# A change to a kernel

A Trainium2 kernel in Tile for eight cores. Each change is traced through the code before it is run; then its result is given, and at the end why.

## The inputs

From the reference program:

~~~python
kernel_name = 'mk_sandwich_d1_jaxref_r4_a0256f'
_drawn_inputs = setup_float32
def setup_float32(seed: int=0):
    np.random.seed(seed)
    _w = jnp.asarray
    def _L0_attn_setup():
        import jax, jax.numpy as jnp
        import numpy as np
        B, T, HID = (16, 128, 256)
        NH, NKV, D = (8, 4, 128)
        THETA = 10000.0
        def _rotate_half(x):
            x1, x2 = (x[..., :x.shape[-1] // 2], x[..., x.shape[-1] // 2:])
            return jnp.concatenate((-x2, x1), axis=-1)
        key = jax.random.key(0)
        k0, k1, k2, k3, k4 = jax.random.split(key, 5)
        s = 0.02
        return {'hidden_states': jax.random.normal(k0, (B, T, HID), dtype=jnp.float32), 'Wq': s * jax.random.normal(k1, (HID, NH * D), dtype=jnp.float32), 'Wk': s * jax.random.normal(k2, (HID, NKV * D), dtype=jnp.float32), 'Wv': s * jax.random.normal(k3, (HID, NKV * D), dtype=jnp.float32), 'Wo': s * jax.random.normal(k4, (NH * D, HID), dtype=jnp.float32)}
    _L0_attn_in = _L0_attn_setup()
    def _L0_ffn_setup():
        import jax, jax.numpy as jnp
        import numpy as np
        N_EXPERTS = 8
        TOP_K = 2
        D_MODEL = 256
        HIDDEN = 1024
        ROUTED_H = 256
        BATCH, SEQ = (2, 1024)
        key = jax.random.key(0)
        ks = jax.random.split(key, 8)
        std = 0.02
        return {'x': jax.random.normal(ks[0], (BATCH, SEQ, D_MODEL), dtype=jnp.float32), 'w12': std * jax.random.normal(ks[1], (N_EXPERTS, 2 * ROUTED_H, D_MODEL), dtype=jnp.float32), 'w3': std * jax.random.normal(ks[2], (N_EXPERTS, D_MODEL, ROUTED_H), dtype=jnp.float32), 'shared_w1': std * jax.random.normal(ks[3], (HIDDEN, D_MODEL), dtype=jnp.float32), 'shared_w2': std * jax.random.normal(ks[4], (HIDDEN, D_MODEL), dtype=jnp.float32), 'shared_w3': std * jax.random.normal(ks[5], (D_MODEL, HIDDEN), dtype=jnp.float32), 'router_w': std * jax.random.normal(ks[6], (N_EXPERTS, D_MODEL), dtype=jnp.float32), 'expert_bias': jnp.zeros((N_EXPERTS,), dtype=jnp.float32)}
    _L0_ffn_in = _L0_ffn_setup()
    _d = {'L0_attn_hidden_states': _L0_attn_in['hidden_states'], 'L0_attn_Wq': _L0_attn_in['Wq'], 'L0_attn_Wk': _L0_attn_in['Wk'], 'L0_attn_Wv': _L0_attn_in['Wv'], 'L0_attn_Wo': _L0_attn_in['Wo'], 'L0_ffn_w12': _L0_ffn_in['w12'], 'L0_ffn_w3': _L0_ffn_in['w3'], 'L0_ffn_shared_w1': _L0_ffn_in['shared_w1'], 'L0_ffn_shared_w2': _L0_ffn_in['shared_w2'], 'L0_ffn_shared_w3': _L0_ffn_in['shared_w3'], 'L0_ffn_router_w': _L0_ffn_in['router_w'], 'L0_ffn_expert_bias': _L0_ffn_in['expert_bias']}
    _x0 = _d['L0_attn_hidden_states']
    _d['L0_attn_hidden_states'] = jax.random.normal(jax.random.fold_in(jax.random.key(0), 1), (16, 512, 256), dtype=_x0.dtype)
    del _x0
    return _d
def setup_float32(seed=0):
    import zlib
    import numpy as np
    out = dict(_drawn_inputs(seed))
    spreads = {'L0_ffn_expert_bias': (0.0, 0.1)}
    factors = {}
    for name, (base, spread) in spreads.items():
        noise = np.random.default_rng([zlib.crc32(name.encode()), seed]).standard_normal(out[name].shape)
        drawn = base * np.exp(spread * noise) if base else spread * noise
        out[name] = jnp.asarray(drawn.astype(out[name].dtype))
    for name, factor in factors.items():
        out[name] = (out[name] * factor).astype(out[name].dtype)
    return out
def setup_inputs():
    return {k: jnp.asarray(v).astype(jnp.bfloat16) for k, v in setup_float32(0).items()}
~~~

## The kernel

This version passes the check below. Parts that the changes do not touch are left out, as marked.

~~~python
from contextlib import ExitStack
import numpy as np
import ml_dtypes
import concourse.bass as bass
from concourse import mybir
from concourse.libnrt import PhysicalAddress, logical_to_physical_core_id
from concourse.replica_groups import get_dma_mask_from_physical
BF = mybir.dt.bfloat16
F = mybir.dt.float32
I32 = mybir.dt.int32
U32 = mybir.dt.uint32
ALU = mybir.AluOpType
ACT = mybir.ActivationFunctionType
ET = mybir.EngineType
AX = mybir.AxisListType
EPS = 1e-5
NH, NKV, T, HID, E = 8, 4, 512, 256, 8
SCALE = 1.0 / float(np.sqrt(128.0))
NT = 15
BAD_AT = 8191.5
def input_shard_spec():
    return {"L0_attn_hidden_states": (("core_a", "core_b", "hbm"), None, None)}
def bf16(a):
    return np.ascontiguousarray(a).astype(ml_dtypes.bfloat16)
def rope_tables():
    d = np.arange(64, dtype=np.float64) * 2.0 / 128.0
    inv = 1.0 / 10000.0**d
    ang = np.outer(inv, np.arange(T, dtype=np.float64))
    cos, sin = np.cos(ang), np.sin(ang)
    return np.stack([bf16(np.concatenate([cos, cos], 0)), bf16(np.concatenate([-sin, sin], 0))], 1)
def small_consts():
    return np.concatenate([bf16(np.eye(128)), bf16(np.triu(np.ones((128, 128)), 1)), bf16(np.ones((128, 128)))], 1)
def route_consts():
    row = np.concatenate([np.arange(8.0), np.arange(4) * 128.0, np.tril(np.ones((8, 8)), -1).ravel(), np.arange(15.0), [0.0]])
    return np.tile(row.astype(np.float32), (128, 1))
def kernel(tc, ins, outs):
# ... lines 37 to 42 left out
    XS = [nc.dram_tensor(f"xslots{b}", [NT * 128, 256], BF) for b in range(2)]
    YS = [nc.dram_tensor(f"yslots{b}", [NT * 128, 256], BF) for b in range(2)]
    es = ExitStack()
    with es:
        W = es.enter_context(tc.sbuf_pool(name="w", bufs=1))
        A = es.enter_context(tc.sbuf_pool(name="act", bufs=1))
        P = es.enter_context(tc.psum_pool(name="ps", bufs=1))
        att = ExitStack()
        Q = att.enter_context(tc.sbuf_pool(name="att", bufs=2))
        M = es.enter_context(tc.sbuf_pool(name="tmp", bufs=2, side="right"))
        def big(dt=F, n=1024):
            return P.tile([128, n], dt, name="big", tag="big", bufs=2)
        def sm(dt=F, n=512):
            return P.tile([128, n], dt, name="sm", tag="sm", bufs=4)
        es.enter_context(tc.manual_schedule(engines={ET.SP, ET.PE, ET.Pool, ET.DVE, ET.Activation}))
        xs = A.tile([128, 8, 256], BF, name="xs")
        xv = x.rearrange("(n p) d -> p n d", p=128)
        cst = W.tile([128, 384], BF, name="cst")
        wq = Q.tile([128, 2, 1024], BF, name="wq", bufs=1)
        wk = Q.tile([128, 2, 512], BF, name="wk", bufs=1)
        wv = Q.tile([128, 2, 512], BF, name="wv", bufs=1)
        cs = Q.tile([128, 2, T], BF, name="cs", bufs=1)
        wo = W.tile([128, 8, 256], BF, name="wo")
        rw = W.tile([8, 256], BF, name="rw")
        rc = W.tile([128, 92], F, name="rc")
        biasb = W.tile([128, 8], BF, name="biasb")
# ... lines 69 to 80 left out
        w1T = W.tile([128, 2, 1024], BF, name="w1T")
        w2T = W.tile([128, 2, 1024], BF, name="w2T")
        w3T = W.tile([128, 8, 256], BF, name="w3T")
        rT = W.tile([128, 2, 16], BF, name="rT")
        weT = W.tile([128, 8, 1536], BF, name="weT")
        neghalf = W.tile([128, 8], F, name="neghalf")
        epst = W.tile([128, 8], F, name="epst")
        zero = W.tile([128, 256], BF, name="zero")
        warm = W.tile([128, 1], F, name="warm")
# ... lines 90 to 92 left out
        nc.scalar.activation(out=warm[:], in_=epst[:, 0:1], func=ACT.Sqrt)
        pw = sm()
        for _ in range(18):
            nc.tensor.matmul(pw[:, 0:256], lhsT=zero[:, 0:128], rhs=zero[:], start=True, stop=True)
        vsb = Q.tile([128, 8, 4, 130], BF, name="vsb", bufs=1)
        nc.gpsimd.memset(vsb[:, :, :, 128:129], 1.0)
        def load_early():
            nc.sync.dma_start(out=wo[:], in_=ins["L0_attn_Wo"][:, :].rearrange("(k p) n -> p k n", p=128))
            nc.sync.dma_start_transpose(out=w1T[:], in_=ins["L0_ffn_shared_w1"][:, :])
            nc.sync.dma_start_transpose(out=w2T[:], in_=ins["L0_ffn_shared_w2"][:, :])
        def load_late():
            nc.sync.dma_start(out=rc[:], in_=rc_d[:, :])
            nc.sync.dma_start(out=biasb[:], in_=ins["L0_ffn_expert_bias"][:].rearrange("(o e) -> o e", o=1).broadcast_to([128, 8]))
            for b in range(2):
                nc.sync.dma_start(out=XS[b][:, :].rearrange("(n p) d -> p n d", p=128), in_=zero[:, None, :].broadcast_to([128, NT, 256]))
            nc.sync.dma_start_transpose(out=w3T[:], in_=ins["L0_ffn_shared_w3"][:, :])
            for e in range(8):
                nc.sync.dma_start_transpose(out=weT[:, e, 0:1024].rearrange("p (k h) -> p k h", k=2), in_=ins["L0_ffn_w12"][e, :, :])
                nc.sync.dma_start_transpose(out=weT[:, e, 1024:1536].rearrange("p (k h) -> p k h", k=2), in_=ins["L0_ffn_w3"][e, :, :])
        def rstd_into(r, var_ap, n):
            ve = M.tile([128, n], F, name="ve", tag=f"ve{n}", bufs=4)
            nc.gpsimd.tensor_tensor(out=ve[:], in0=var_ap, in1=epst[:, 0:n], op=ALU.add)
            nc.gpsimd.tensor_tensor(out=r[:], in0=ve[:], in1=neghalf[:, 0:n], op=ALU.pow)
        def rstd_of(var_ap, n, tag):
            r = A.tile([128, n], F, name="rs" + tag)
            rstd_into(r, var_ap, n)
            return r
        def stats_later(src, mv_out):
            st = M.tile([128, 6], F, name="st", bufs=6)
            nc.vector.bn_stats(out=st[:], in_=src)
            yield
            nc.vector.bn_aggr(out=mv_out, in_=st[:])
        def stats(src, mv_out):
            for _ in stats_later(src, mv_out):
                pass
        xT = Q.tile([128, 2, 1024], BF, name="xT", bufs=1)
        qk = Q.tile([128, 8, 3, T], BF, name="qk", bufs=1)
        def ln_in(b):
            mv = A.tile([128, 4, 2], F, name=f"mv1_{b}")
            xh = Q.tile([128, 4, 256], BF, name="xh")
            rs = M.tile([128, 4], F, name="rs1")
            for n in range(4):
                stats(xs[:, 4 * b + n, :], mv[:, n, :])
            nc.scalar.activation(out=rs[:], in_=mv[:, :, 1], func=ACT.Sqrt, bias=epst[:, 0:1])
            nc.vector.reciprocal(out=rs[:], in_=rs[:])
            for n in range(4):
                nc.vector.tensor_scalar(out=xh[:, n, :], in0=xs[:, 4 * b + n, :], scalar1=mv[:, n, 0:1], scalar2=rs[:, n : n + 1], op0=ALU.subtract, op1=ALU.mult)
            return xh
        def ln_turn(b, xh, hh):
            pt = sm(BF, 1024)
            for n in (2 * hh, 2 * hh + 1):
                for k in range(2):
                    o = k * 256 + (n - 2 * hh) * 128
                    nc.tensor.transpose(pt[:, o : o + 128], xh[:, n, k * 128 : (k + 1) * 128], ident)
            c0 = b * 512 + hh * 256
            nc.scalar.copy(out=xT[:, :, c0 : c0 + 256], in_=pt[:, 0:512].rearrange("p (k t) -> p k t", k=2))
        turning = []
        def turn_step():
            if turning:
                turning.pop(0)()
        def qk_chunk(b, c, pool_t2):
            p = big()
            for i in range(2):
                h = 2 * c + i
# ... lines 157 to 160 left out
            raw = Q.tile([128, 2, T], BF, name="raw", bufs=4)
            swp = Q.tile([128, 2, T], BF, name="swp", bufs=11)
            nc.scalar.copy(out=raw[:], in_=p[:].rearrange("p (i t) -> p i t", i=2))
            nc.sync.dma_start(out=swp[0:64], in_=raw[64:128])
            nc.sync.dma_start(out=swp[64:128], in_=raw[0:64])
# ... lines 166 to 168 left out
            def second():
                eng = nc.gpsimd if pool_t2 else nc.vector
                eng.tensor_tensor(out=swp[:], in0=swp[:], in1=sb, op=ALU.mult)
            def both():
                nc.vector.tensor_tensor(out=dst, in0=dst, in1=swp[:], op=ALU.add)
# ... lines 174 to 176 left out
            else:
                turning.append(lambda: (second(), both()))
        def v_tile(b, n):
            p = sm()
            for k in range(2):
                nc.tensor.matmul(p[:], lhsT=xT[:, k, (4 * b + n) * 128 : (4 * b + n + 1) * 128], rhs=wv[:, k, :], start=(k == 0), stop=(k == 1))
            nc.scalar.copy(out=vsb[:, 4 * b : 4 * b + 4, n, 0:128], in_=p[:].rearrange("p (g d) -> p g d", g=4))
        def qkv(b):
            for ci, c in enumerate([4, 0, 1, 5, 2, 3]):
                qk_chunk(b, c, ci in ((1, 3, 5), (1, 3))[b])
                yield
                if ci in (1, 2):
                    for n in (2 * ci - 2, 2 * ci - 1):
                        v_tile(b, n)
                        yield
        osb = A.tile([128, 8, 4, 2, 128], BF, name="osb")
        rl = A.tile([128, 2, 32], F, name="rl")
        rlv = rl[:].rearrange("p b (i h) -> p b i h", i=4)
        PARTS = ([(0, 512)], [(1, 384)], [(2, 256), (3, 128)])
        def attn(b):
            def score(g, widths, ptiles):
                p = big()
                tot = sum(w for _, w in widths)
                pt = Q.tile([128, 2, tot], BF, name=f"pt{widths[0][0]}", bufs=3)
                for i in range(2):
                    off = 0
                    for j, w in widths:
                        nc.tensor.matmul(p[:, i * 512 + off : i * 512 + off + w], lhsT=qk[:, 4 * b + g, 2, j * 128 : (j + 1) * 128], rhs=qk[:, 4 * b + g, i, j * 128 : 512], start=True, stop=True)
                        off += w
                nc.scalar.activation(out=pt[:], in_=p[:].rearrange("p (i t) -> p i t", i=2)[:, :, 0:tot], func=ACT.Exp, scale=SCALE)
                off = 0
                for j, w in widths:
                    nc.gpsimd.affine_select(out=pt[:, :, off : off + 128], in_=pt[:, :, off : off + 128], pattern=[[0, 2], [1, 128]], compare_op=ALU.is_ge, fill=0.0, base=0, channel_multiplier=-1)
                    ptiles.append((pt, off))
                    off += w
            def weighted(g, i, ptiles):
                po = sm()
                for h in range(2):
                    for j in range(i + 1):
                        pt, off = ptiles[j]
                        s = off + (i - j) * 128
                        nc.tensor.matmul(po[:, h * 129 : (h + 1) * 129], lhsT=pt[:, h, s : s + 128], rhs=vsb[:, 4 * b + g, j, 0:129], start=(j == 0), stop=(j == i))
                pov = po[:, 0:258].rearrange("p (h d) -> p h d", h=2)
                r2 = rlv[:, b, i, 2 * g : 2 * g + 2]
                nc.vector.reciprocal(out=r2, in_=pov[:, :, 128])
                yield
                nc.vector.tensor_tensor(out=osb[:, 4 * b + g, i, :, :], in0=pov[:, :, 0:128], in1=r2[:, :, None].broadcast_to([128, 2, 128]), op=ALU.mult)
            prev = []
            for w in PARTS:
                score(0, w, prev)
                yield []
            for g in range(4):
                cur = []
                for w, rows in zip(PARTS, ((0, 1), (2,), (3,))):
                    if g < 3:
                        score(g + 1, w, cur)
                    yield [weighted(g, i, prev) for i in rows]
                prev = cur
        def range_flag():
            ok = A.tile([128, 64], F, name="ok")
            okb = A.tile([128, 64], BF, name="okb")
            flat = rl[:].rearrange("p b n -> p (b n)")
            nc.vector.tensor_scalar(out=ok[:], in0=flat, scalar1=1e-20, scalar2=None, op0=ALU.is_ge)
            nc.vector.scalar_tensor_tensor(out=okb[:], in0=flat, scalar=1e30, in1=ok[:], op0=ALU.is_le, op1=ALU.mult)
            yield
            pf = sm()
            nc.tensor.matmul(pf[0:1, 0:64], lhsT=ones[:, 0:1], rhs=okb[:], start=True, stop=True)
            cnt = A.tile([1, 1], F, name="okc")
            nc.vector.tensor_reduce(out=cnt[:], in_=pf[0:1, 0:64], axis=AX.X, op=ALU.add)
            bad = flag["bad"] = A.tile([1, 1], I32, name="bad")
            nc.vector.tensor_scalar(out=bad[:], in0=cnt[:], scalar1=BAD_AT, scalar2=None, op0=ALU.is_lt)
            yield
        flag = {}
        def one(ap):
            return ap.rearrange("p o d -> p (o d)")
        def one2(ap):
            return ap.rearrange("p o q d -> p (o q d)")
        def attn_true_max():
            with tc.For_i(0, 8) as bg:
                with tc.For_i(0, 2) as r:
                    for i in range(4):
                        n = (i + 1) * 128
                        p = sm()
                        nc.tensor.matmul(p[:, 0:n], lhsT=one2(qk[:, bass.ds(bg, 1), bass.ds(r, 1), i * 128 : n]), rhs=one(qk[:, bass.ds(bg, 1), 2, 0:n]), start=True, stop=True)
                        s = Q.tile([128, 512], F, name="fs", tag="swp", bufs=11)
                        nc.scalar.copy(out=s[:, 0:n], in_=p[:, 0:n])
                        nc.gpsimd.affine_select(out=s[:, i * 128 : n], in_=s[:, i * 128 : n], pattern=[[-1, 128]], compare_op=ALU.is_ge, fill=-3.0e38, base=0, channel_multiplier=1)
                        m = M.tile([128, 1], F, name="fm")
                        nc.vector.tensor_reduce(out=m[:], in_=s[:, 0:n], axis=AX.X, op=ALU.max)
                        nc.vector.tensor_scalar(out=s[:, 0:n], in0=s[:, 0:n], scalar1=m[:], scalar2=None, op0=ALU.subtract)
                        pe = Q.tile([128, 1024], BF, name="fp", tag="raw", bufs=4)
                        nc.scalar.activation(out=pe[:, 0:n], in_=s[:, 0:n], func=ACT.Exp, scale=SCALE)
                        tp = sm(BF, 1024)
                        for j in range(i + 1):
                            nc.tensor.transpose(tp[:, j * 128 : (j + 1) * 128], pe[:, j * 128 : (j + 1) * 128], ident)
                        ts = Q.tile([128, 1024], BF, name="ft", tag="raw", bufs=4)
                        nc.vector.tensor_copy(out=ts[:, 0:n], in_=tp[:, 0:n])
                        po = sm()
                        for j in range(i + 1):
                            nc.tensor.matmul(po[:, 0:129], lhsT=ts[:, j * 128 : (j + 1) * 128], rhs=one(vsb[:, bass.ds(bg, 1), j, 0:129]), start=(j == 0), stop=(j == i))
                        rr = M.tile([128, 1], F, name="fr")
                        nc.vector.reciprocal(out=rr[:], in_=po[:, 128:129])
                        nc.vector.tensor_scalar(out=one2(osb[:, bass.ds(bg, 1), i, bass.ds(r, 1), :]), in0=po[:, 0:128], scalar1=rr[:], scalar2=None, op0=ALU.mult)
        def post_again():
            with tc.For_i(0, 4) as i:
                pt = sm(BF, 1024)
                for h in range(8):
                    nc.tensor.transpose(pt[:, h * 128 : (h + 1) * 128], one(osb[:, h // 2, bass.ds(i, 1), h % 2, :]), ident)
                oT = Q.tile([128, 8, 128], BF, name="fo", tag="swp", bufs=11)
                nc.scalar.copy(out=oT[:], in_=pt[:].rearrange("p (h t) -> p h t", h=8))
                pa = sm()
                for h in range(8):
                    nc.tensor.matmul(pa[:, 0:256], lhsT=oT[:, h, :], rhs=wo[:, h, :], start=(h == 0), stop=(h == 7))
                ma, mb = M.tile([128, 2], F, name="fma"), M.tile([128, 2], F, name="fmb")
                ra, rb = M.tile([128, 1], F, name="fra"), M.tile([128, 1], F, name="frb")
                xa = M.tile([128, 256], F, name="fxa", bufs=1)
                stats(pa[:, 0:256], ma[:])
                rstd_into(ra, ma[:, 1:2], 1)
                nc.vector.scalar_tensor_tensor(out=xa[:], in0=pa[:, 0:256], scalar=ra[:], in1=one(xs[:, bass.ds(i, 1), :]), op0=ALU.mult, op1=ALU.add)
                stats(xa[:], mb[:])
                rstd_into(rb, mb[:, 1:2], 1)
                nc.vector.tensor_copy(out=one(x1[:, bass.ds(i, 1), :]), in_=xa[:])
                nc.vector.scalar_tensor_tensor(out=nca[:, bass.ds(i, 1)], in0=ma[:, 0:1], scalar=-1.0, in1=ra[:], op0=ALU.mult, op1=ALU.mult)
                xb = M.tile([128, 256], BF, name="fxb", bufs=1)
                nc.vector.tensor_scalar(out=xb[:], in0=xa[:], scalar1=mb[:, 0:1], scalar2=rb[:], op0=ALU.subtract, op1=ALU.mult)
                nc.vector.tensor_copy(out=one(xh2[:, bass.ds(i, 1), :]), in_=xb[:])
                pf = sm(BF, 1024)
                for k in range(2):
                    nc.tensor.transpose(pf[:, k * 128 : (k + 1) * 128], xb[:, k * 128 : (k + 1) * 128], ident)
                for k in range(2):
                    nc.scalar.copy(out=x2T[:, k, bass.ds(i * 128, 128)], in_=pf[:, k * 128 : (k + 1) * 128])
        def shared_h_again(b, units):
            hs = hs_of[b]
            with tc.For_i(0, units) as j:
                p = big()
                for half in range(2):
                    for k in range(2):
                        nc.tensor.matmul(p[:, half * 512 : (half + 1) * 512], lhsT=(w1T, w2T)[half][:, k, bass.ds(j * 128, 128)], rhs=x2T[:, k, b * 512 : (b + 1) * 512], start=(k == 0), stop=(k == 1))
                s = M.tile([128, 512], BF, name="silu", bufs=3)
                nc.scalar.activation(out=s[:], in_=p[:, 0:512], func=ACT.Silu)
                nc.vector.tensor_tensor(out=one(hs[:, bass.ds(j, 1), :]), in0=s[:], in1=p[:, 512:1024], op=ALU.mult)
        x1 = A.tile([128, 8, 256], F, name="x1")
        nca = A.tile([128, 8], F, name="nca")
        xh2 = A.tile([128, 8, 256], BF, name="xh2")
        x2T = A.tile([128, 2, 1024], BF, name="x2T")
        turns = {}
        def post(b, order):
            mva = A.tile([128, 4, 2], F, name=f"mva{b}")
            mvb = A.tile([128, 4, 2], F, name=f"mvb{b}")
            oTs, pas, rsa = {}, {}, {}
            def turn(i):
                pt = sm(BF, 1024)
                for h in range(8):
                    nc.tensor.transpose(pt[:, h * 128 : (h + 1) * 128], osb[:, 4 * b + h // 2, i, h % 2, :], ident)
                if i not in oTs:
                    oTs[i] = M.tile([128, 8, 128], BF, name="oT", bufs=4)
                nc.scalar.copy(out=oTs[i][:], in_=pt[:].rearrange("p (h t) -> p h t", h=8))
                yield
            turns[b] = turn
            rsb = {}
            def project(i):
                n = 4 * b + i
                pa = pas[i] = sm()
                for h in range(8):
                    nc.tensor.matmul(pa[:, 0:256], lhsT=oTs[i][:, h, :], rhs=wo[:, h, :], start=(h == 0), stop=(h == 7))
                yield from stats_later(pa[:, 0:256], mva[:, i, :])
                if "P" not in order:
                    rsa[i] = rstd_of(mva[:, i, 1:2], 1, f"a{n}")
            def residual(i):
                n = 4 * b + i
                nc.vector.scalar_tensor_tensor(out=x1[:, n, :], in0=pas[i][:, 0:256], scalar=rsa[i][:], in1=xs[:, n, :], op0=ALU.mult, op1=ALU.add)
                nc.vector.scalar_tensor_tensor(out=nca[:, n : n + 1], in0=mva[:, i, 0:1], scalar=-1.0, in1=rsa[i][:], op0=ALU.mult, op1=ALU.mult)
                yield
                yield from stats_later(x1[:, n, :], mvb[:, i, :])
                if "P" not in order:
                    rsb[i] = rstd_of(mvb[:, i, 1:2], 1, f"b{n}")
            def both(mv, rs, tag, j):
                r = rstd_of(mv[:, 2 * j : 2 * j + 2, 1], 2, f"{tag}{b}{j}")
                for q in range(2):
                    rs[2 * j + q] = r[:, q : q + 1]
                yield
            def normal(i):
                n = 4 * b + i
                nc.vector.tensor_scalar(out=xh2[:, n, :], in0=x1[:, n, :], scalar1=mvb[:, i, 0:1], scalar2=rsb[i][:], op0=ALU.subtract, op1=ALU.mult)
                yield
            def flip(i):
                n = 4 * b + i
                pt = sm(BF, 1024)
                for k in range(2):
                    nc.tensor.transpose(pt[:, k * 128 : (k + 1) * 128], xh2[:, n, k * 128 : (k + 1) * 128], ident)
                nc.scalar.copy(out=x2T[:, :, n * 128 : (n + 1) * 128], in_=pt[:, 0:256].rearrange("p (k t) -> p k t", k=2))
                yield
            fs = {"T": turn, "A": project, "B": residual, "C": normal, "F": flip, "P": lambda j: both(mva, rsa, "p", j), "Q": lambda j: both(mvb, rsb, "q", j)}
            for slot in order.split():
                yield [fs[slot[0]](int(slot[1]))]
        gate = A.tile([128, 8, 2], F, name="gate")
        idx = A.tile([128, 8, 2], I32, name="idx")
        eis = {}
        keep = {}
        def kept(name, b, shape, dt, pool=A):
            if (name, b) not in keep:
                keep[name, b] = pool.tile(shape, dt, name=f"{name}{b}", bufs=1)
            return keep[name, b]
        def route(b):
            pr = sm()
            for i in range(4):
                for k in range(2):
                    nc.tensor.matmul(pr[:, i * 8 : (i + 1) * 8], lhsT=x2T[:, k, (4 * b + i) * 128 : (4 * b + i + 1) * 128], rhs=rT[:, k, 0:8], start=(k == 0), stop=(k == 1))
            sc = kept("sc", b, [128, 4, 8], F)
            nc.scalar.activation(out=sc[:], in_=pr[:, 0:32].rearrange("p (i e) -> p i e", i=4), func=ACT.Tanh, scale=0.5)
            yield
            nc.vector.tensor_scalar(out=sc[:], in0=sc[:], scalar1=0.5, scalar2=0.5, op0=ALU.mult, op1=ALU.add)
            sel = M.tile([128, 4, 8], F, name="sel")
            nc.vector.tensor_tensor(out=sel[:], in0=sc[:], in1=biasb[:, None, :].broadcast_to([128, 4, 8]), op=ALU.add)
            m8 = M.tile([128, 4, 8], F, name="m8")
            mi = M.tile([128, 4, 8], U32, name="mi")
            for i in range(4):
                nc.vector.max(out=m8[:, i, :], in_=sel[:, i, :])
            for i in range(4):
                nc.vector.max_index(out=mi[:, i, :], in_max=m8[:, i, :], in_values=sel[:, i, :])
            yield
            mf = M.tile([128, 4, 2], F, name="mf")
            nc.vector.tensor_copy(out=mf[:], in_=mi[:, :, 0:2])
            oh = kept("oh", b, [128, 4, 2, 8], F)
            nc.vector.tensor_tensor(out=oh[:], in0=mf[:, :, :, None].broadcast_to([128, 4, 2, 8]), in1=rc[:, None, None, 0:8].broadcast_to([128, 4, 2, 8]), op=ALU.is_equal)
            ohs = kept("ohs", b, [128, 4, 8], BF)
            nc.vector.tensor_tensor(out=ohs[:], in0=oh[:, :, 0, :], in1=oh[:, :, 1, :], op=ALU.add)
            yield
            pc = sm()
            for i in range(4):
                nc.tensor.matmul(pc[:, 32:40], lhsT=ones, rhs=ohs[:, i, :], start=(i == 0), stop=(i == 3))
            for i in range(4):
                nc.tensor.matmul(pc[:, i * 8 : i * 8 + 8], lhsT=upper, rhs=ohs[:, i, :], start=True, stop=(i == 0))
                for q in range(i):
                    nc.tensor.matmul(pc[:, i * 8 : i * 8 + 8], lhsT=ones, rhs=ohs[:, q, :], start=False, stop=(q == i - 1))
            gt = M.tile([128, 8, 4], F, name="gt")
            nc.vector.tensor_tensor(out=gt[:], in0=pc[:, 32:40, None].broadcast_to([128, 8, 4]), in1=rc[:, None, 8:12].broadcast_to([128, 8, 4]), op=ALU.is_gt)
            nt = kept("nt", b, [128, 8], F)
            nc.vector.tensor_reduce(out=nt[:], in_=gt[:], axis=AX.X, op=ALU.add)
            yield
            cm = M.tile([128, 8, 8], F, name="cm")
            nc.vector.tensor_tensor(out=cm[:], in0=nt[:, None, :].broadcast_to([128, 8, 8]), in1=rc[:, 12:76].rearrange("p (a b) -> p a b", a=8), op=ALU.mult)
            first = kept("first", b, [128, 8], F)
            nc.vector.tensor_reduce(out=first[:], in_=cm[:], axis=AX.X, op=ALU.add)
            pm = kept("pm", b, [128, 4, 8], F)
            nc.vector.scalar_tensor_tensor(out=pm[:], in0=first[:, None, :].broadcast_to([128, 4, 8]), scalar=128.0, in1=pc[:, 0:32].rearrange("p (i e) -> p i e", i=4), op0=ALU.mult, op1=ALU.add)
            yield
            pp = M.tile([128, 4, 2, 8], F, name="pp")
            nc.vector.tensor_tensor(out=pp[:], in0=oh[:], in1=pm[:, :, None, :].broadcast_to([128, 4, 2, 8]), op=ALU.mult)
            pf = M.tile([128, 4, 2], F, name="pf")
            nc.vector.tensor_reduce(out=pf[:], in_=pp[:], axis=AX.X, op=ALU.add)
            nc.vector.tensor_copy(out=idx[:, 4 * b : 4 * b + 4, :], in_=pf[:])
            yield
        def route_ids(b):
            nt, first, oh, sc = (keep[name, b] for name in ("nt", "first", "oh", "sc"))
            last = M.tile([1, 8], F, name="last")
            nc.vector.tensor_tensor(out=last[:], in0=first[0:1, :], in1=nt[0:1, :], op=ALU.add)
            le = M.tile([1, 15, 8], F, name="le")
            nc.vector.tensor_tensor(out=le[:], in0=rc[0:1, 76:91, None].broadcast_to([1, 15, 8]), in1=last[:, None, :].broadcast_to([1, 15, 8]), op=ALU.is_ge)
            ef = M.tile([1, 16], F, name="ef")
            nc.vector.tensor_reduce(out=ef[:, 0:15], in_=le[:], axis=AX.X, op=ALU.add)
            ei = A.tile([1, 16], I32, name=f"ei{b}")
            nc.vector.tensor_scalar(out=ei[:, 0:15], in0=ef[:, 0:15], scalar1=7.0, scalar2=None, op0=ALU.min)
            eis[b] = ei
            yield
            tg = M.tile([128, 4, 2, 8], F, name="tg")
            nc.vector.tensor_tensor(out=tg[:], in0=oh[:], in1=sc[:, :, None, :].broadcast_to([128, 4, 2, 8]), op=ALU.mult)
            nc.vector.tensor_reduce(out=gate[:, 4 * b : 4 * b + 4, :], in_=tg[:], axis=AX.X, op=ALU.add)
            yield
        def route_scatter(b):
            sc_ins = []
            for i in range(4):
                for k in range(2):
                    n = 4 * b + i
                    d = nc.gpsimd.indirect_dma_start(out=XS[b][:, :], out_offset=bass.IndirectOffsetOnAxis(ap=idx[:, n, k : k + 1], axis=0), in_=xh2[:, n, :], in_offset=None)
                    for q in sc_ins:
                        tc.declare_no_dep(d.ins, q, reason="every (token, choice) has a slot of its own")
                    sc_ins.append(d.ins)
                    yield
        osend = A.tile([128, 8, 256], BF, name="osend")
        hs_of = {}
        late = []
        def flush():
            while late:
                late.pop(0)()
        def shared_h(b):
            ts = slice(b * 512, (b + 1) * 512)
            hs = hs_of[b] = kept("hs", b, [128, 8, 512], BF, C if b else A)
            def unit(j):
                if b and j % 3 == 2:
                    p = [sm(), sm()]
                else:
                    pb = big()
                    p = [pb[:, 0:512], pb[:, 512:1024]]
                for half in range(2):
                    for k in range(2):
                        wsrc = (w1T if half == 0 else w2T)[:, k, j * 128 : (j + 1) * 128]
                        nc.tensor.matmul(p[half][:, 0:512], lhsT=wsrc, rhs=x2T[:, k, ts], start=(k == 0), stop=(k == 1))
                s = M.tile([128, 512], BF, name="silu", bufs=3)
                nc.scalar.activation(out=s[:], in_=p[0][:, 0:512], func=ACT.Silu)
                flush()
                late.append(lambda: nc.vector.tensor_tensor(out=hs[:, j, :], in0=s[:], in1=p[1][:, 0:512], op=ALU.mult))
            for j in range(8):
                unit(j)
                yield
        def shared_y(b, i, js=range(8), stop=False, py=None):
            py = py or sm()
            for j in js:
                nc.tensor.matmul(py[:, 0:256], lhsT=hs_of[b][:, j, i * 128 : (i + 1) * 128], rhs=w3T[:, j, :], start=(j == 0), stop=stop and j == 7)
            return py
        def sparse_load(b, between=lambda a, z: None):
            xg = []
            for a, z in ((0, 4), (4, 8), (8, 12), (12, 15)):
                xg.append(C.tile([128, 2, (z - a) * 128], BF, name=f"xg{a}", bufs=1))
                nc.sync.dma_start_transpose(out=xg[-1][:], in_=XS[b][a * 128 : z * 128, :])
                between(a, z)
            return xg
        def expert_load(b, tiles):
            for a in range(tiles[0], tiles[-1] + 1, 4):
                z = min(a + 4, tiles[-1] + 1)
                _, vals = nc.values_load_multi_w_load_instructions(eis[b][0:1, a:z], engines=[ET.SP], min_val=0, max_val=7, skip_runtime_bounds_check_because="a count of experts clamped to 7")
                for t in range(a, z):
                    we[b, t] = C.tile([128, 1024], BF, name=f"we{t}", bufs=1)
                    nc.sync.dma_start(out=we[b, t][:], in_=weT[:, bass.ds(vals[t - a], 1), 0:1024].rearrange("p o m -> p (o m)"))
        we = {}
        def sparse(b, xg):
            pairs = [(t, min(2, NT - t)) for t in range(0, NT, 2)]
            hps, ev = {}, {}
            def load_ids(u):
                if u < len(pairs):
                    t0, w = pairs[u]
                    _, vals = nc.values_load_multi_w_load_instructions(eis[b][0:1, t0 : t0 + w], engines=[ET.PE], min_val=0, max_val=7, skip_runtime_bounds_check_because="a count of experts clamped to 7")
                    ev.update({t0 + q: v for q, v in enumerate(vals)})
            def up(u):
                t0, w = pairs[u]
                p = big()
                for q in range(w):
                    t = t0 + q
# ... lines 515 to 519 left out
                s = M.tile([128, 2, 256], BF, name="silu", bufs=3)
                nc.scalar.activation(out=s[:, 0:w, :], in_=pv[:, 0:w, 0:256], func=ACT.Silu)
                hps[u] = C.tile([128, 2, 256], BF, name="hp", bufs=4)
                nc.vector.tensor_tensor(out=hps[u][:, 0:w, :], in0=s[:, 0:w, :], in1=pv[:, 0:w, 256:512], op=ALU.mult)
            def down(u):
                t0, w = pairs[u]
                py = sm()
                for q in range(w):
                    for k in range(2):
                        nc.tensor.matmul(py[:, q * 256 : (q + 1) * 256], lhsT=hps[u][:, q, k * 128 : (k + 1) * 128], rhs=weT[:, bass.ds(ev[t0 + q], 1), 1024 + k * 256 : 1024 + (k + 1) * 256].rearrange("p o m -> p (o m)"), start=(k == 0), stop=(k == 1))
                ys = C.tile([128, 2, 256], BF, name="ys", bufs=3)
                nc.scalar.copy(out=ys[:, 0:w, :], in_=py[:, 0 : 256 * w].rearrange("p (q d) -> p q d", d=256))
                (nc.sync if b and u >= 6 else nc.scalar).dma_start(out=YS[b][t0 * 128 : (t0 + w) * 128, :].rearrange("(q p) d -> p q d", p=128), in_=ys[:, 0:w, :])
            load_ids(0)
            load_ids(1)
            yield
            for u in range(len(pairs) + 2):
                load_ids(u + 2)
                if u < len(pairs):
                    up(u)
                if u >= 2:
                    down(u - 2)
                yield
        def gather(b, i):
            yg = C.tile([128, 2, 256], BF, name="yg", bufs=4)
            for k in range(2):
                n = 4 * b + i
                nc.gpsimd.indirect_dma_start(out=yg[:, k, :], out_offset=None, in_=YS[b][:, :], in_offset=bass.IndirectOffsetOnAxis(ap=idx[:, n, k : k + 1], axis=0))
            return yg
        mvy = A.tile([128, 8, 2], F, name="mvy")
        rsy = {}
        def gate_diag(n):
            dg = C.tile([128, 2, 128], BF, name="dg", bufs=8)
            for k in range(2):
                nc.vector.tensor_scalar(out=dg[:, k, :], in0=ident, scalar1=gate[:, n, k : k + 1], scalar2=None, op0=ALU.mult)
            return dg
        def add_routed(n, py, dg, yg, tail, held=None):
            if held is not None:
                nc.tensor.matmul(py[:, 0:256], lhsT=ident, rhs=held, start=True, stop=False)
            for k in range(2):
                nc.tensor.matmul(py[:, 0:256], lhsT=dg[:, k, :], rhs=yg[:, k, :], start=False, stop=(k == 1))
            stats(py[:, 0:256], mvy[:, n, :])
            if tail:
                rsy[n] = A.tile([128, 1], F, name=f"rsy{n}")
                nc.scalar.activation(out=rsy[n][:], in_=mvy[:, n, 1:2], func=ACT.Sqrt, bias=epst[:, 0:1])
            else:
                rsy[n] = rstd_of(mvy[:, n, 1:2], 1, f"y{n}")
        def finish(n, py, tail=False):
            if tail:
                z = C.tile([128, 256], F, name="z")
                nc.vector.reciprocal(out=rsy[n][:], in_=rsy[n][:])
                nc.vector.tensor_scalar(out=z[:], in0=py[:, 0:256], scalar1=mvy[:, n, 0:1], scalar2=rsy[n][:], op0=ALU.subtract, op1=ALU.mult)
                nc.vector.tensor_tensor(out=osend[:, n, :], in0=z[:], in1=x1[:, n, :], op=ALU.add)
                return
            acc = C.tile([128, 256], F, name="acc")
            cb = M.tile([128, 1], F, name="cb")
            nc.vector.scalar_tensor_tensor(out=acc[:], in0=py[:, 0:256], scalar=rsy[n][:], in1=x1[:, n, :], op0=ALU.mult, op1=ALU.add)
            nc.vector.scalar_tensor_tensor(out=cb[:], in0=mvy[:, n, 0:1], scalar=rsy[n][:], in1=nca[:, n : n + 1], op0=ALU.mult, op1=ALU.subtract, reverse1=True)
            nc.scalar.activation(out=osend[:, n, :], in_=acc[:], func=ACT.Identity, bias=cb[:])
        def together(gens):
            gens = list(gens)
            while gens:
                for g in list(gens):
                    if next(gens[gens.index(g)], gens) is gens:
                        gens.remove(g)
        def group(gen, count=1):
            return [g for _ in range(count) for g in next(gen, None) or ()]
        def step(gen, count=1):
            for _ in range(count):
                together(next(gen, None) or ())
        def drain(gen):
            for gens in gen:
                together(gens or ())
        def own_store(a, z):
            nc.sync.dma_start(out=out[a * 128 : z * 128, :].rearrange("(n p) d -> p n d", p=128), in_=osend[:, a:z, :])
        xh_0 = ln_in(0)
        ln_turn(0, xh_0, 0)
        ln_turn(0, xh_0, 1)
        xh_1 = ln_in(1)
        nc.scalar.activation(out=warm[:], in_=epst[:, 0:1], func=ACT.Exp)
        q0, q1 = qkv(0), qkv(1)
        step(q0, 2)
        ln_turn(1, xh_1, 0)
        step(q0, 2)
        ln_turn(1, xh_1, 1)
        step(q0, 2)
        for _ in range(4):
            turn_step()
            step(q0)
        for _ in range(10):
            turn_step()
            step(q1)
        load_early()
        a0 = attn(0)
        for t in range(15):
            turn_step()
            step(a0)
        while turning:
            turn_step()
        load_late()
        prt = sm(BF, 1024)
        for k in range(2):
            nc.tensor.transpose(prt[:, k * 16 : k * 16 + 8], rw[:, k * 128 : (k + 1) * 128], ident[0:8, 0:8])
        nc.vector.tensor_copy(out=rT[:, :, 0:8], in_=prt[:, 0:32].rearrange("p (k e) -> p k e", k=2)[:, :, 0:8])
        a1, p0, r0 = attn(1), post(0, "T0 T1 A0 T2 A1 B0 T3 A2 B1 C0 A3 B2 C1 F0 B3 C2 F1 C3 F2 F3"), route(0)
        for t in range(15):
            front = group(p0, 2)
            together(front + group(a1))
            if t == 14:
                step(r0)
        drain(a1)
        h0, f, p1 = shared_h(0), range_flag(), post(1, "T0 T1 T2 T3 A0 A1 P0 A2 B0 B1 A3 Q0 P1 C0 C1 B2 B3 F0 F1 Q1 C2 C3 F2 F3")
        step(f)
        step(r0)
        step(h0)
        step(f)
        step(r0)
        step(p1, 2)
        step(r0)
        step(h0)
        step(r0, 2)
        step(h0)
        flush()
        rv = nc.values_load(flag["bad"][0:1, 0:1], min_val=0, max_val=1, skip_runtime_bounds_check_because="a comparison result")
        with tc.If(rv > 0):
            attn_true_max()
            post_again()
            shared_h_again(0, 3)
            together([turns[1](0), turns[1](1)])
            again = route(0)
            step(again, 6)
        att.close()
        C = es.enter_context(tc.sbuf_pool(name="moe", bufs=2))
        nc.scalar.activation(out=warm[:], in_=epst[:, 0:1], func=ACT.Silu)
        r1 = route(1)
        r0i, r0s = route_ids(0), route_scatter(0)
        step(r0i)
        expert_load(0, range(NT))
        ysh = C.tile([128, 4, 256], BF, name="ysh", bufs=1)
        pys = {}
        def early_y():
            for js in (range(5), range(5, 6)):
                for i in range(2):
                    pys[i] = shared_y(0, i, js, py=pys.get(i))
                    yield
        def held_y(i):
            py = shared_y(0, i, *((range(6, 8), True, pys[i]) if i < 2 else (range(8), True)))
            nc.scalar.copy(out=ysh[:, i, :], in_=py[:, 0:256])
        L = {"y": early_y(), "r": r1, "p": p1, "s": r0s, "i": r0i, "h": h0, "f": iter(lambda: flush(), 1)}
        for slot in "s s p p s p p p s s p pp p p p h h pp f s s s h pp pp p f h y y pp f h pp y y r f r r i".split():
            together([g for what in slot for g in group(L[what])])
        drain(h0)
        flush()
        drain(r0s)
        drain(r0i)
        xg0 = sparse_load(0)
        s0 = sparse(0, xg0)
        for i in range(3):
            held_y(i)
        step(s0)
        step(r1, 3)
        held_y(3)
        r1i, r1s = route_ids(1), route_scatter(1)
        drain(r1s)
        step(s0)
        step(r1i)
        expert_load(1, range(0, 2))
        for u in range(1, 4):
            step(s0)
            expert_load(1, range(2 * u, 2 * u + 2))
        step(s0)
        drain(r1i)
        step(s0, 3)
        xg1 = sparse_load(1, lambda a, z: expert_load(1, range(8 + a // 2, min(10 + a // 2, NT))))
        s1, h1 = sparse(1, xg1), shared_h(1)
        step(s1)
        step(h1)
        step(s0)
        step(h1)
        step(s0)
        step(h1)
        flush()
        step(s1)
        drain(s0)
        step(s1)
        yg0 = [gather(0, i) for i in range(4)]
        dg0 = [gate_diag(i) for i in range(4)]
        pys = {}
        def routed_0(i):
            pys[i] = sm()
            add_routed(i, pys[i], dg0[i], yg0[i], False, held=ysh[:, i, :])
        step(s1)
        dgs = []
        for i in range(4):
            dgs.append(gate_diag(4 + i))
            step(s1)
        routed_0(0)
        step(s1)
        routed_0(1)
        step(s1)
        finish(0, pys[0])
        routed_0(2)
        step(s1)
        drain(s1)
        routed_0(3)
# ... lines 725 to 727 left out
        rx = [osb[:].rearrange("p a b c d -> p (a b c d)")[:, 0:7168], C.tile([128, 7168], BF, name="rx", bufs=1)[:]]
# ... lines 729 to 731 left out
        with tc.collective(replica_groups=[list(range(8))], shared_outs=rx, shared_ins=[xg1[-1][:]], sems=len(pieces)) as cc:
            def ship(sends, takes):
                for arm in tc.SwitchCoreId([ET.Pool, ET.SP]):
                    rank = arm.logical % 8
                    base = arm.logical - rank
                    def phys(r):
                        return PhysicalAddress.from_phys(logical_to_physical_core_id(base + r, arm.node_id_4), node_id=arm.node_id_4)
                    if rank:
                        for pi in sends:
                            a, z = pieces[pi]
                            dst = phys(0)
                            cc.remote_dma(
# ... lines 744 to 747 left out
                                routing_id=dst.rid,
                                dma_engine_mask=get_dma_mask_from_physical(arm.pa.phys, dst.phys),
                            )
                        continue
                    own_store(pieces[takes[0]][0], pieces[takes[-1]][1]) if takes[-1] < 2 else None
                    if 0 in takes:
                        cc.wait_entry_barrier(synchronizes=[])
                    tot = sum(bin(get_dma_mask_from_physical(phys(r).phys, arm.pa.phys)).count("1") for r in range(1, 8))
                    for pi in takes:
                        a, z = pieces[pi]
# ... lines 758 to 781 left out
~~~

## The check

Each version is built for the chip and then run in the instruction-level simulator with its race detector on. The run must end, and the outputs must be finite and agree with the reference within bounds. A version can fail by a data race, a semaphore race, a deadlock, NaN or inf, wrong values, a read of memory that it has not written, or a refusal by the build. The simulator fills memory that was never written with NaN and refuses most reads of bytes that still belong to an earlier tile. Tile gives a tile its slot at its first write; tiles of one tag take their slots in the order in which the code first writes them, while other ready work may be reordered; a deadlock over slots is found when the kernel is built.

## Change 1, to the kernel above

~~~diff
--- before.py
+++ after.py
@@ -256,7 +256,7 @@
                 with tc.For_i(0, 2) as r:
                     for i in range(4):
                         n = (i + 1) * 128
-                        p = sm()
+                        p = big()
                         nc.tensor.matmul(p[:, 0:n], lhsT=one2(qk[:, bass.ds(bg, 1), bass.ds(r, 1), i * 128 : n]), rhs=one(qk[:, bass.ds(bg, 1), 2, 0:n]), start=True, stop=True)
                         s = Q.tile([128, 512], F, name="fs", tag="swp", bufs=11)
                         nc.scalar.copy(out=s[:, 0:n], in_=p[:, 0:n])
@@ -266,12 +266,12 @@
                         nc.vector.tensor_scalar(out=s[:, 0:n], in0=s[:, 0:n], scalar1=m[:], scalar2=None, op0=ALU.subtract)
                         pe = Q.tile([128, 1024], BF, name="fp", tag="raw", bufs=4)
                         nc.scalar.activation(out=pe[:, 0:n], in_=s[:, 0:n], func=ACT.Exp, scale=SCALE)
-                        tp = sm(BF, 1024)
+                        tp = big(BF, 2048)
                         for j in range(i + 1):
                             nc.tensor.transpose(tp[:, j * 128 : (j + 1) * 128], pe[:, j * 128 : (j + 1) * 128], ident)
                         ts = Q.tile([128, 1024], BF, name="ft", tag="raw", bufs=4)
                         nc.vector.tensor_copy(out=ts[:, 0:n], in_=tp[:, 0:n])
-                        po = sm()
+                        po = big()
                         for j in range(i + 1):
                             nc.tensor.matmul(po[:, 0:129], lhsT=ts[:, j * 128 : (j + 1) * 128], rhs=one(vsb[:, bass.ds(bg, 1), j, 0:129]), start=(j == 0), stop=(j == i))
                         rr = M.tile([128, 1], F, name="fr")
@@ -279,11 +279,11 @@
                         nc.vector.tensor_scalar(out=one2(osb[:, bass.ds(bg, 1), i, bass.ds(r, 1), :]), in0=po[:, 0:128], scalar1=rr[:], scalar2=None, op0=ALU.mult)
         def post_again():
             with tc.For_i(0, 4) as i:
-                pt = sm(BF, 1024)
+                pt = big(BF, 2048)
                 for h in range(8):
                     nc.tensor.transpose(pt[:, h * 128 : (h + 1) * 128], one(osb[:, h // 2, bass.ds(i, 1), h % 2, :]), ident)
                 oT = Q.tile([128, 8, 128], BF, name="fo", tag="swp", bufs=11)
-                nc.scalar.copy(out=oT[:], in_=pt[:].rearrange("p (h t) -> p h t", h=8))
+                nc.scalar.copy(out=oT[:], in_=pt[:, 0:1024].rearrange("p (h t) -> p h t", h=8))
                 pa = sm()
                 for h in range(8):
                     nc.tensor.matmul(pa[:, 0:256], lhsT=oT[:, h, :], rhs=wo[:, h, :], start=(h == 0), stop=(h == 7))
@@ -319,7 +319,7 @@
         nca = A.tile([128, 8], F, name="nca")
         xh2 = A.tile([128, 8, 256], BF, name="xh2")
         x2T = A.tile([128, 2, 1024], BF, name="x2T")
-        turns = {}
+        stages = {}
         def post(b, order):
             mva = A.tile([128, 4, 2], F, name=f"mva{b}")
             mvb = A.tile([128, 4, 2], F, name=f"mvb{b}")
@@ -332,11 +332,12 @@
                     oTs[i] = M.tile([128, 8, 128], BF, name="oT", bufs=4)
                 nc.scalar.copy(out=oTs[i][:], in_=pt[:].rearrange("p (h t) -> p h t", h=8))
                 yield
-            turns[b] = turn
             rsb = {}
             def project(i):
                 n = 4 * b + i
-                pa = pas[i] = sm()
+                if i not in pas:
+                    pas[i] = sm()
+                pa = pas[i]
                 for h in range(8):
                     nc.tensor.matmul(pa[:, 0:256], lhsT=oTs[i][:, h, :], rhs=wo[:, h, :], start=(h == 0), stop=(h == 7))
                 yield from stats_later(pa[:, 0:256], mva[:, i, :])
@@ -367,8 +368,9 @@
                 nc.scalar.copy(out=x2T[:, :, n * 128 : (n + 1) * 128], in_=pt[:, 0:256].rearrange("p (k t) -> p k t", k=2))
                 yield
             fs = {"T": turn, "A": project, "B": residual, "C": normal, "F": flip, "P": lambda j: both(mva, rsa, "p", j), "Q": lambda j: both(mvb, rsb, "q", j)}
+            stages[b] = lambda slots: [fs[slot[0]](int(slot[1])) for slot in slots.split()]
             for slot in order.split():
-                yield [fs[slot[0]](int(slot[1]))]
+                yield stages[b](slot)
         gate = A.tile([128, 8, 2], F, name="gate")
         idx = A.tile([128, 8, 2], I32, name="idx")
         eis = {}
@@ -628,24 +630,29 @@
             if t == 14:
                 step(r0)
         drain(a1)
-        h0, f, p1 = shared_h(0), range_flag(), post(1, "T0 T1 T2 T3 A0 A1 P0 A2 B0 B1 A3 Q0 P1 C0 C1 B2 B3 F0 F1 Q1 C2 C3 F2 F3")
+        before = "T0 T1 T2 T3 A0 A1"
+        h0, f, p1 = shared_h(0), range_flag(), post(1, before + " P0 A2 B0 B1 A3 Q0 P1 C0 C1 B2 B3 F0 F1 Q1 C2 C3 F2 F3")
         step(f)
+        step(p1)
+        step(r0)
+        step(p1)
+        step(r0)
+        step(f)
+        step(p1)
         step(r0)
         step(h0)
-        step(f)
+        step(r0)
+        step(p1)
         step(r0)
         step(p1, 2)
-        step(r0)
-        step(h0)
-        step(r0, 2)
-        step(h0)
         flush()
         rv = nc.values_load(flag["bad"][0:1, 0:1], min_val=0, max_val=1, skip_runtime_bounds_check_because="a comparison result")
         with tc.If(rv > 0):
             attn_true_max()
             post_again()
-            shared_h_again(0, 3)
-            together([turns[1](0), turns[1](1)])
+            shared_h_again(0, 1)
+            for g in stages[1](before):
+                together([g])
             again = route(0)
             step(again, 6)
         att.close()
@@ -666,7 +673,7 @@
             py = shared_y(0, i, *((range(6, 8), True, pys[i]) if i < 2 else (range(8), True)))
             nc.scalar.copy(out=ysh[:, i, :], in_=py[:, 0:256])
         L = {"y": early_y(), "r": r1, "p": p1, "s": r0s, "i": r0i, "h": h0, "f": iter(lambda: flush(), 1)}
-        for slot in "s s p p s p p p s s p pp p p p h h pp f s s s h pp pp p f h y y pp f h pp y y r f r r i".split():
+        for slot in "p p s s p p p s p p s s pp h pp f h pp f s s s p h pp f h pp y y f h y y f h r f r h r f i".split():
             together([g for what in slot for g in group(L[what])])
         drain(h0)
         flush()
~~~

### Trace

1. Hunks in order.
 - `attn_true_max`: `p`, `tp`, `po` move from tag `sm` (4 slots, one bank each) to tag `big` (2 slots, two banks each); `tp` is `big(BF, 2048)`.
 - `post_again`: `pt` moves to `big(BF, 2048)`, and its copy reads `pt[:, 0:1024]`.
 - `turns` becomes `stages`; `stages[b]` builds stage generators from a slot string.
 - `project` reuses `pas[i]` if it already exists.
 - Before the `If`: `p1` takes six steps, `h0` one instead of three, and `r0` keeps five. Inside the `If`: `shared_h_again(0, 1)` and a replay of `before`.
 - After the `If`: a new slot string interleaves `p`, `s`, `h`, `f`, `y`, `r`, `i`.

2. `big` shapes. `big(BF, 2048)` is 4096 bytes per partition, equal to 1024 fp32, so the tag keeps its slot size: 2 x 2 banks plus 4 `sm` banks is 8. `tp` writes at most 512 bf16 (1 KiB) and `pt` 1024 bf16 (2 KiB), both inside the slot's first bank. The matmuls into `p[:, 0:n]` have n at most 512, one bank. All are legal.

3. Do two `big` slots suffice in `attn_true_max`? `p` is last read by `nc.scalar.copy(out=s[:, 0:n], ...)`, before `tp` is written; `tp` is last read by `tensor_copy` into `ts`, before `po` is written. At most one is needed at a time. The `big` tile of shared unit 0 has its last reader in `late`, and `flush()` runs before the `If`. Closed.

4. `sm` slots over the `If`. A0 and A1 have run, so `pas[0]` and `pas[1]` of batch 1 are live; B0 and B1 read them later. Two slots remain. In `post_again`, `pa` is finished before `pf` is written. The replay's `turn` needs one slot at a time, and `project` rewrites the held tiles. `route(0)` needs `pr`, then `pc`. Nothing there needs more than two.

5. Step counts before the `If`. `p1` takes 1+1+1+1+2 = 6 steps: T0 T1 T2 T3 A0 A1, which is exactly `before`. `r0` had one step at `t == 14` and now takes five, reaching its sixth yield after `idx`. `f` takes two, so `flag["bad"]` is set before `values_load`. `stages[1]` is set on the first `next(p1)`. Each count matches its use.

6. Is the replay complete? T0 to T3 rewrite `oTs[i]` from the new `osb`; A0 and A1 restart `pas[i]` with `start=(h == 0)` and rewrite `mva[:, i, :]`. P0, which reads `mva`, comes after the `If`. `h0` has issued only unit 0, which `shared_h_again(0, 1)` recomputes. The set of replayed work equals the set of work done early.

7. `p` count in the new string: 2, 3, 2, then pp pp pp, p, pp, pp: 7 + 6 + 1 + 4 = 18, and 24 - 6 = 18. All of `p1` is issued before the first `y`. `s` count: 2+1+2+3 = 8, the whole of `route_scatter`.

8. `h`, `f` and `y` by hand. `unit(j)` calls `flush()` first, then does `late.append(...)` with the multiply that writes `hs[:, j, :]`; that multiply is issued only by a later `flush()`. Unit 0 is flushed before the `If`. Then:
 - `pp h`: unit 1, `late` = [m1].
 - `pp f`: m1 issued. `h`: unit 2, `late` = [m2].
 - `pp f`: m2 issued. `s s s p h`: unit 3, `late` = [m3].
 - `pp f`: m3 issued. `h`: unit 4, `late` = [m4].
 - `pp`: two stages of `p1`, F2 and F3.
 - `y y`: `early_y` first runs `range(5)` for i = 0 and 1.

9. What does that first `y` read? `shared_y(0, 0, range(5))` issues matmuls with `lhsT=hs_of[b][:, j, i * 128 : (i + 1) * 128]` for j = 0 to 4. Is m4 issued by then? Flushes occur at an `f` slot, at the start of a `unit`, or as explicit calls. Between the fourth `h` and the first `y` stands only `pp`, and `flip` calls no `flush`. The next `f` follows both `y` slots. So `hs[:, 4, :]` is read with no earlier write in program order.

10. Could something else have filled those bytes? `hs` for b = 0 is `kept("hs", 0, ..., A)` with `bufs=1`, a tile of its own. Its writers are the `late` multiplies, by `j`, and `shared_h_again(0, 1)`, which writes j = 0 only. Column block 4 has no writer before. Tile derives dependencies from the traced order, so m4 is placed as a write after that read, and no wait can put it in front.

11. Comparison with the removed string, to test the count. There units 0 to 2 were done early, then `h h` issued units 3 and 4 (the second flushing m3), `f` m4, `h` unit 5, `f` m5, `h` unit 6, then `y y`. Blocks 0 to 4 were written. The new string starts two units behind and puts `y y` one flush too early. The count in step 8 therefore stands.

12. The second pair, `f h y y`: the `f` issues m4, `h` issues unit 5 and leaves m5 in `late`, and `y y` then runs `range(5, 6)`, which reads `hs[:, 5, :]`. The same fault occurs again at j = 5. Later `f h r f r h r f` issues m5 to m7, and `held_y` reads 6 and 7 only after `drain(h0)` and `flush()`, which is fine.

13. Remaining places. `r` slots: three steps of `route(1)` follow all F stages, so `x2T` is ready. `pys[0]` and `pys[1]` hold two `sm` slots and `pr` takes another; that fits. Lines of `qk_chunk`, `route_ids`, `ship` and `sparse` left out do not bear on `hs`.

14. Weighing. The PSUM moves and the replay close. The certain fault is the read of `hs[:, 4, :]` on every schedule: the PE consumes SBUF that nothing has written. The NaN fill would then spread through `py`, `ysh` and the output, but the unwritten read comes first and is the likely report. A NaN report is the second possibility.

Verdict before the run: it reads memory that it has not written, or goes out of bounds (chance of passing: 3 in 100).

### Result

The version read memory that it had not written, or went out of bounds.

~~~text
concourse.bass_interp.WorkerFailure: Worker process crashed during simulation: 1 (exit code 1), 2 (exit code 1), 3 (exit code 1), 4 (exit code 1), 5 (exit code 1), 6 (exit code 1), 7 (exit code 1), 8 (exit code 1)
Worker 1 raised RuntimeError: Attempt to read data for sbuf tensor hs0_1144 (id: 148) accessed memory that's uninitialized
(The other workers' errors are in this exception's `raised`, and on stderr.)
~~~

## Trying a fix

Steps 9 and 12 found this fault: `hs0_1144` (id 148), named by worker 1, is `kept("hs", 0)`. The new slot string puts each `y y` pair before the `f` that issues m4 or m5, so both flushes must move ahead of those reads.

~~~diff
--- before.py
+++ after.py
@@ -674,5 +674,5 @@
             nc.scalar.copy(out=ysh[:, i, :], in_=py[:, 0:256])
         L = {"y": early_y(), "r": r1, "p": p1, "s": r0s, "i": r0i, "h": h0, "f": iter(lambda: flush(), 1)}
-        for slot in "p p s s p p p s p p s s pp h pp f h pp f s s s p h pp f h pp y y f h y y f h r f r h r f i".split():
+        for slot in "p p s s p p p s p p s s pp h pp f h pp f s s s p h pp f h pp f y y h f y y h r f r h r f i".split():
             together([g for what in slot for g in group(L[what])])
         drain(h0)
~~~

With `h pp f y y`, m4 is issued before `range(5)` reads blocks 0 to 4; with `h f y y`, m5 is issued before block 5 is read. Counts of `h`, `p`, `s`, `y`, `f`, `r` and `i` stay the same. At most one multiply stays deferred between slots, so two `big` slots still suffice, and the two `pys` tiles leave two `sm` slots. A fault hidden in the `If` replay or the left-out lines remains the main risk, a small one. Chance of passing: 90 in 100.

The patched version passed the check.

The pass confirms that with both flushes moved the run reads nothing unwritten, and that the build finds no deadlock; the patched version was not run on a chip. It cures the fault and keeps the whole change apart from the order in the slot string. The run did not test the two moves separately.

## Why change 1 failed

The rule comes from the code and the message: a read traced before the first write of its bytes sees unwritten bytes, and no wait can put the write in front. Here the write is issued by a `flush()` and not by the `h` slot of its unit, so a block counts as written only after the flush that follows its unit.

Before the change, three units were started ahead of the `If`, and the string issued m3 to m7, m3 inside unit 4 and each of the others at an `f`: m4 and m5 each had theirs before the `y` pair that reads their block.

A chip would be harmed by the failing version: the matmul would take whatever SBUF held, because the multiply is issued after it (not run).

The trace in hindsight. Step 9 decided it, on the count in step 8, and the message bears it out as far as the tensor; it does not name the block, which follows from the order of the code. A false detail, in step 9: flushes "at the start of a `unit`"; `flush()` stands after that unit's matmuls and its Silu, just before `late.append`. In step 8 the word "first" holds only against `late.append`. The count is unchanged by it. Another false detail, in step 13: `route_ids` is printed whole, so none of its lines are left out; nothing turns on it.

The second fault, in step 12, follows from the code; its read comes later on the PE than the read of block 4, and the failing run does not show it apart. The patched version lacks it too, since its fifth `f` precedes the second `y y`.

The patched version still contains the PSUM moves and the replay, so the build accepted the slots of steps 3 and 4, and the step counts of step 5 held in the run. The arm under `rv > 0` runs only when `bad` is set, and nothing shown says that it ran, so the values of the replay in step 6 rest on the code alone.

To carry over. When a hand-written slot string that interleaves generators is reordered and a write is deferred into a list, count producer slots and flush slots before each consumer slot, and check that the flush of the last block read comes first.
